# A change to a kernel

A Trainium2 kernel in Tile for eight cores. Each change is traced through the code before it is run; then its result is given, and at the end why.

## The inputs

From the reference program:

~~~python
kernel_name = 'mk_sandwich_d1_jaxref_r4_3758f4'
_drawn_inputs = setup_float32
def setup_float32(seed: int=0):
    np.random.seed(seed)
    _w = jnp.asarray
    def _L0_attn_setup():
        import jax, jax.numpy as jnp
        import numpy as np
        H_HEADS = 16
        SEG = 64
        EPS = 1e-06
        key = jax.random.key(0)
        ks = jax.random.split(key, 6)
        B, T, D = (2, 1024, 256)
        sc = 1.0 / np.sqrt(D)
        return {'x': jax.random.normal(ks[0], (B, T, D), jnp.float32), 'norm_w': jnp.ones((D,), jnp.float32), 'Wq': jax.random.normal(ks[1], (D, D), jnp.float32) * sc, 'Wk': jax.random.normal(ks[2], (D, D), jnp.float32) * sc, 'Wv': jax.random.normal(ks[3], (D, D), jnp.float32) * sc, 'Wo': jax.random.normal(ks[4], (D, D), jnp.float32) * sc, 'Wu': jax.random.normal(ks[5], (D, D), jnp.float32) * sc}
    _L0_attn_in = _L0_attn_setup()
    def _L0_ffn_setup():
        import jax, jax.numpy as jnp
        import numpy as np
        H = 256
        I = 256
        E = 16
        K = 4
        LIMIT = 7.0
        ALPHA = 1.702
        EPS = 1e-05
        key = jax.random.key(0)
        ks = jax.random.split(key, 8)
        x = jax.random.normal(ks[0], (2, 128, H), dtype=jnp.float32)
        norm_scale = jnp.ones((H,), dtype=jnp.float32)
        wg = jax.random.normal(ks[1], (H, E), dtype=jnp.float32) * 0.02
        bg = jax.random.normal(ks[2], (E,), dtype=jnp.float32) * 0.02
        w1 = jax.random.normal(ks[3], (E, H, 2 * I), dtype=jnp.float32) * 0.02
        b1 = jax.random.normal(ks[4], (E, 2 * I), dtype=jnp.float32) * 0.02
        w2 = jax.random.normal(ks[5], (E, I, H), dtype=jnp.float32) * 0.02
        b2 = jax.random.normal(ks[6], (E, H), dtype=jnp.float32) * 0.02
        return {'x': x, 'norm_scale': norm_scale, 'wg': wg, 'bg': bg, 'w1': w1, 'b1': b1, 'w2': w2, 'b2': b2}
    _L0_ffn_in = _L0_ffn_setup()
    _d = {'L0_attn_x': _L0_attn_in['x'], 'L0_attn_norm_w': _L0_attn_in['norm_w'], 'L0_attn_Wq': _L0_attn_in['Wq'], 'L0_attn_Wk': _L0_attn_in['Wk'], 'L0_attn_Wv': _L0_attn_in['Wv'], 'L0_attn_Wo': _L0_attn_in['Wo'], 'L0_attn_Wu': _L0_attn_in['Wu'], 'L0_ffn_norm_scale': _L0_ffn_in['norm_scale'], 'L0_ffn_wg': _L0_ffn_in['wg'], 'L0_ffn_bg': _L0_ffn_in['bg'], 'L0_ffn_w1': _L0_ffn_in['w1'], 'L0_ffn_b1': _L0_ffn_in['b1'], 'L0_ffn_w2': _L0_ffn_in['w2'], 'L0_ffn_b2': _L0_ffn_in['b2']}
    _x0 = _d['L0_attn_x']
    _d['L0_attn_x'] = jax.random.normal(jax.random.fold_in(jax.random.key(0), 1), (2, 2048, 256), dtype=_x0.dtype)
    del _x0
    return _d
def setup_float32(seed=0):
    import zlib
    import numpy as np
    out = dict(_drawn_inputs(seed))
    spreads = {'L0_attn_norm_w': (1.0, 0.2), 'L0_ffn_norm_scale': (1.0, 0.6)}
    factors = {'L0_attn_Wu': 4.224,
     'L0_ffn_wg': 4.835,
     'L0_ffn_bg': 8.0,
     'L0_ffn_w1': 4.676,
     'L0_ffn_b1': 8.0,
     'L0_ffn_w2': 4.537,
     'L0_ffn_b2': 26.988}
    for name, (base, spread) in spreads.items():
        noise = np.random.default_rng([zlib.crc32(name.encode()), seed]).standard_normal(out[name].shape)
        drawn = base * np.exp(spread * noise) if base else spread * noise
        out[name] = jnp.asarray(drawn.astype(out[name].dtype))
    for name, factor in factors.items():
        out[name] = (out[name] * factor).astype(out[name].dtype)
    return out
def setup_inputs():
    return {k: jnp.asarray(v).astype(jnp.bfloat16) for k, v in setup_float32(0).items()}
~~~

## The kernel

This version passes the check below. Parts that the changes do not touch are left out, as marked.

~~~python
import math
import ml_dtypes
import numpy as np
import concourse.bass as bass
from concourse import mybir
BF = mybir.dt.bfloat16
F32 = mybir.dt.float32
A = mybir.ActivationFunctionType
O = mybir.AluOpType
X = mybir.AxisListType.X
G8 = [list(range(8))]
BIG = 1.0e30
ALPHA = 1.702
# ... lines 14 to 19 stand in the diff
    p = np.arange(128)
    ident = np.eye(128)
    tri = (p[:, None] <= p[None, :]).astype(np.float32)
    sel8 = (p[:, None] // 16 == np.arange(8)[None, :]).astype(np.float32)
    seg = (p[:, None] // 64 == np.arange(2)[None, :]).astype(np.float32) / 64.0
    par = ((p[:, None] // 16) % 2).astype(np.float32)
    m34 = np.concatenate([np.repeat(1 - par, 17, axis=1), np.repeat(par, 17, axis=1)], axis=1)
    cb = np.concatenate([ident, tri, sel8, seg, m34], axis=1).astype(ml_dtypes.bfloat16)
    same = (p[:, None] // 64) == (p[None, :] // 64)
    mcur = ((p[None, :] <= p[:, None]) & same) / ((p[:, None] % 64 + 1) * 16.0)
    nh = np.full((128, 4), -0.5)
    d0 = np.ones((128, 32))
    eps = np.tile(np.array([[1e-5, 1e-5 * 1e-6, 1e-5 * 1e-5]]), (128, 1))
    cf = np.concatenate([mcur, 1 - par, par, nh, d0, eps], axis=1).astype(np.float32)
    tab = np.zeros((8, 128, 128), np.float32)
    tb = np.zeros((8, 128, 20), np.float32)
    n = np.arange(32)
    for c in range(8):
        q = c % 4
        for t in range(4):
# ... lines 40 to 46 left out
def kernel(tc, ins, outs):
    nc = tc.nc
    V, S, P, T, D = nc.vector, nc.scalar, nc.gpsimd, nc.tensor, nc.sync
# ... lines 50 to 55 left out
    gt_d = [nc.dram_tensor("gate_rows%d" % c, [16, 128 * len(ch)], BF) for c, ch in enumerate(CHUNKS)]
# ... lines 57 to 59 left out
        tc.add_manual_dep(i.ins, w.ins.name, mybir.DependencyInfo(mybir.DependencyClass.Sync, mybir.DependencyReason.DATA), reason="later")
    with tc.sbuf_pool(name="sb", bufs=1) as sb, tc.psum_pool(name="ps", bufs=6) as pp, tc.psum_pool(name="pc", bufs=1) as pcc:
        def t_(shape, dt, name, bufs=None, tag=None):
# ... lines 63 to 80 left out
        D.dma_start(out=x[0][:], in_=xv[0])
        S.dma_start(out=x[1][:], in_=xv[1])
        D.dma_start(out=cb[:], in_=cb_d[:, :])
        D.dma_start(out=cf[:], in_=cf_d[:, :])
# ... lines 85 to 88 left out
        ldw("k", S)
        ldw("v", D)
        nwr = t_([2, 128], BF, "nwr")
        S.dma_start(out=nwr[:], in_=ins["L0_attn_norm_w"].rearrange("(o p) -> o p", o=2))
        ldw("u", D)
        ldw("q", S)
        ldw("o", D)
        D.dma_start(out=tab[:], in_=tab_d[bass.ds(pid, 1)].rearrange("a p f -> (a p) f"))
        D.dma_start(out=tbb[:], in_=tb_d[bass.ds(pid, 1)].rearrange("a p f -> (a p) f"))
# ... lines 98 to 118 left out
        bb = t_([128, 32], F32, "bb")
        P.memset(one1[:], 1.0)
# ... lines 121 to 163 left out
        at = [t_([128, 16, 128], BF, "at%d" % j, bufs=4, tag="at4") for j in range(4)]
        Sb = t_([128, 32, 34], BF, "Sb")
        STr = t_([128, 2, 4, 128], BF, "STr")
        STz = t_([32, 2, 128], BF, "STz")
        pre = t_([128, 4, 2, 17], BF, "pre")
        stt = [t_([128, 2, 8, 17], BF, "stt%d" % j) for j in range(4)]
        rdn = [t_([128, 16], F32, "rdn%d" % j) for j in range(4)]
        NC = len(CHUNKS)
        CW_ = [len(ch) for ch in CHUNKS]
        NW = [128 * w for w in CW_]
        def tc_(f, dt, name):
            return [t_(f(w), dt, name + str(c)) for c, w in enumerate(CW_)]
        att = t_([128, 4, 256], BF, "att")
        x1 = t_([128, 4, 256], F32, "xres")
        x1c = t_([128, 4, 256], F32, "x1c")
        yb = t_([128, 4, 256], BF, "yb")
        ob = t_([128, 4, 256], BF, "ob")
        attT = tc_(lambda w: [128, 2, 128 * w], BF, "attT")
        hl = tc_(lambda w: [128, 2, w, 256], BF, "hl")
        hiT = tc_(lambda w: [128, 2, 128 * w], BF, "hiT")
# ... lines 184 to 189 stand in the diff
        mv4 = tc_(lambda w: [128, w, 2], F32, "mv4")
        r2 = tc_(lambda w: [128, w], F32, "r2")
        r3 = tc_(lambda w: [128, 2, w], F32, "r3")
        r4 = tc_(lambda w: [128, w], F32, "r4")
        sh = tc_(lambda w: [128, w], F32, "sh")
        lg = tc_(lambda w: [128, w, 16], F32, "lg")
        t8 = tc_(lambda w: [128, w, 8], F32, "t8")
        rmx = tc_(lambda w: [128, w], F32, "rmx")
        rep = tc_(lambda w: [128, w, 16], F32, "rep")
        ex = tc_(lambda w: [128, w, 16], F32, "ex")
        en = tc_(lambda w: [128, w, 16], F32, "en")
        gs = tc_(lambda w: [128, w], F32, "gs")
        zw = t_([128, 512], BF, "zw")
        one_f = t_([1, 1], F32, "one_f")
        trib = tri.unsqueeze(1).to_broadcast([128, 4, 128])
        hidx = {}
        for half in range(2):
            for pr in range(2):
                for g in range(4):
                    hidx[half * 8 + g * 2 + pr] = g * 4 + half * 2 + pr
# ... lines 210 to 218 stand in the diff
        boost = [0.0]
        def task(alts, r="", w="", c="", new="", pri=None, lat=0.0):
            tasks.append(dict(bst=boost[0], alts=alts, r=r.split(), w=w.split(), c=c.split(), new=new.split(), pri=pri, lat=lat, i=len(tasks)))
            for k in c.split():
                left[k] = left.get(k, 0) + 1
            return tasks[-1]
        def t1(e, d, fn, **kw):
            return task([(e, d, fn)], **kw)
        def B(key):
            if key not in tl:
                tl[key] = pf(key)
            return tl[key]
        def Bb(key):
            if key not in tl:
                tl[key] = pb(key)
            return tl[key]
        def N(key, shape, dt, tag):
            if key not in tl:
                tl[key] = t_(shape, dt, key, bufs=CAP[tag], tag=tag)
            return tl[key]
        def H(key):
            if key not in tl:
                tl[key] = pcc.tile([128, 2, 256], F32, name=key, tag="acc%d" % (int(key[-1]) % 2))
            return tl[key]
# ... lines 243 to 249 left out
        def copy2(dst, src, da, dd):
            return [("D", dd, lambda: V.tensor_copy(dst(), src())), ("A", da, lambda: S.copy(dst(), src()))]
        def rsq(dst, var, pairs, name, w):
            tmp = t_([128, len(pairs), w], F32, name)
            def f1():
                for i, (eps, scale) in enumerate(pairs):
                    V.tensor_scalar(tmp[:, i], var, scale, eps, op0=O.mult, op1=O.add)
            def f2():
                P.tensor_tensor(dst, tmp[:].rearrange("p a b -> p (a b)"), nhalf[:, 0:w * len(pairs)], op=O.pow)
# ... lines 259 to 270 left out
        def norm(s, dst, k, name):
            def f():
                for j in range(2):
                    V.tensor_scalar(dst[s][:, j], x[s][:, j], mv1[s][:, j, 0:1], r1[s][:, k, j:j + 1], op0=O.subtract, op1=O.mult)
            t1("D", 0.56, f, r="r1%d x%d" % (s, s), w=name + str(s))
        def transp(s, src, dst, name, rk, wk, pri=None, f=FA, w=2):
            def mm():
                p_ = Bb(name)
# ... lines 279 to 281 left out
            t1("E", pe(256 * w, 2 * w, f), mm, r=rk + " cb", w="b:" + name, new="b:" + name)
            task(copy2(lambda: fl(dst), lambda: Bb(name)[:, 0:256 * w], 0.04 + 0.22 * w, 0.07 + 0.13 * w), r="b:" + name, w=wk)
        t1("P", 0.5, lambda: P.memset(zw[:], 0.0), w="zw")
        def tblload():
            P.memset(one_f[:], 0.0)
        t1("P", 0.1, tblload, w="one_f")
        t1("A", 1.4, lambda: S.activation(one_f[:], one_f[:], A.Exp), w="one_f")
        def memva():
            for s in range(2):
                P.memset(va[s][:, :, :, 16:17], 1.0)
        t1("P", 0.3, memva, w="va1")
# ... lines 293 to 295 left out
        t1("E", 2.56, warm, r="zw", new="b:warm", w="b:warm")
# ... lines 297 to 299 left out
        t1("D", 0.9, getpid, w="b4", pri=500)
        for s in range(2):
# ... lines 302 to 307 left out
            t1("P", 0.98, f2, r="t1%d cf" % s, w="r1%d" % s)
        def nwt():
            T.transpose(Bb("pnw")[:, 0:2], nwr[:], ident[0:2, 0:2])
        t1("E", 0.1, nwt, r="nwr cb", w="b:pnw", new="b:pnw")
        t1("A", 0.1, lambda: S.copy(nw[:], Bb("pnw")[:, 0:2]), r="b:pnw", w="nw")
        def wtr(key, w, off, stride):
            for o in range(2):
                for dh in range(2):
                    c = off + dh * stride + o * 128
                    T.transpose(Bb(key)[:, c:c + 128], wn[w][:, o, dh * 128:dh * 128 + 128], ident)
        t1("E", 0.4, lambda: wtr("pwk", "k", 0, 512), r="wk cb", c="b:pwk", new="b:pwk")
        t1("E", 0.4, lambda: wtr("pwk", "v", 256, 512), r="wv cb", c="b:pwk")
        for dh in range(2):
            t1("A", 0.57, lambda dh=dh: S.activation(wkvT[:, dh].rearrange("p a b -> p (a b)"), Bb("pwk")[:, dh * 512:dh * 512 + 512], A.Copy, scale=nw[:, dh:dh + 1]), r="b:pwk nw", w="wkvT%d" % dh)
# ... lines 322 to 329 left out
        def kv_act(j):
            e_ = N("e%d" % j, [128, 256], F32, "e")
            S.activation(e_[:], B("kv%d" % j)[:, 0:256], A.Relu, scale=-1.0)
            S.activation(e_[:], e_[:], A.Exp, scale=-1.0)
        for j in range(4):
            s, jj = j // 2, j % 2
            t1("E", 0.5, lambda j=j: kv_mm(j), r="xnT%d wkvT0 wkvT1" % s, w="b:kv%d" % j, new="b:kv%d" % j)
            t1("A", 0.7, lambda j=j: kv_act(j), r="b:kv%d" % j, w="e:%d" % j, new="e:%d" % j)
            task(copy2(lambda s=s, jj=jj: va[s][:, jj, :, 0:16], lambda j=j: B("kv%d" % j)[:, 256:512].rearrange("p (h v) -> p h v", h=16), 0.45, 0.33), r="b:kv%d va1" % j, w="va%d" % (10 + j))
            t1("D", 0.34, lambda s=s, jj=jj, j=j: V.scalar_tensor_tensor(pk[s][:, jj], B("kv%d" % j)[:, 0:256], 0.0, tl["e%d" % j][:], op0=O.max, op1=O.add), r="b:kv%d e:%d" % (j, j), w="pk%d" % j)
# ... lines 340 to 347 left out
        t1("E", 0.25, pm1, r="a0 a1 cb", w="b:pm", new="b:pm")
        task(copy2(lambda: mT[:].rearrange("p a b -> p (a b)"), lambda: B("pm")[:, 0:16], 0.1, 0.08), r="b:pm", w="mT")
        t1("E", 0.1, pm2, r="mT wu", w="b:pm")
        task(copy2(lambda: vm[:].rearrange("p a b -> p (a b)"), lambda: B("pm")[:, 16:32], 0.1, 0.08), r="b:pm", w="vm")
        gates = {}
        def gather(dst, src, key):
            with tc.collective(replica_groups=G8, shared_outs=[dst[:]], sems=1) as cc:
                (recv,) = cc.sems
                inc = cc.remote_dma_broadcast_einops(dst[:], src, remote_sem=recv, repeat="R p f -> S p R f")
                gates[key] = cc.wait_inc(recv, inc, acquire=[dst[:]])
        t1("P", 0.1, lambda: gather(agm, vm[:].rearrange("p a b -> p (a b)"), "m"), r="vm", w="agm", lat=2.0)
# ... lines 359 to 366 left out
        for j in range(4):
            t1("E", 0.3, lambda j=j: s_mm(j), r="pk%d va%d" % (j, 10 + j), c="b:pS0 b:pS1", new="b:pS0 b:pS1" if j == 0 else "")
        pv = lambda b: B("pS%d" % b)[:, 0:272].rearrange("p (a c) -> p a c", c=34)
        def s_a():
            for q in range(2):
                S.activation(tmpS[1][:, :, 17 * q:17 * q + 17], pv(1)[:, :, 17 * q:17 * q + 17], A.Copy, scale=par[q])
        def s_b(b):
            tv = tmpS[b][:].rearrange("p (j a) c -> p j a c", a=2)
            V.tensor_tensor(Sm[:, :, b], tv[:, :, :, 0:17], tv[:, :, :, 17:34], op=O.add)
        t1("D", 0.35, lambda: V.tensor_tensor(tmpS[0][:], pv(0), m34.unsqueeze(1).to_broadcast([128, 8, 34]), op=O.mult), r="b:pS0", w="tmpS0")
        t1("A", 0.55, s_a, r="b:pS1", w="tmpS1")
# ... lines 378 to 383 left out
        t1("P", 0.1, gs_, r="Sm0 Sm1", w="ags", lat=4.2)
        t1("E", 0.4, lambda: wtr("pwq", "q", 0, 256), r="wq cb", w="b:pwq", new="b:pwq")
        def wqs():
            for dh in range(2):
                S.activation(wqT[:, dh], Bb("pwq")[:, dh * 256:dh * 256 + 256], A.Copy, scale=nw[:, dh:dh + 1])
        def wqd():
            for dh in range(2):
                V.tensor_scalar(wqT[:, dh], Bb("pwq")[:, dh * 256:dh * 256 + 256], nw[:, dh:dh + 1], None, op0=O.mult)
        task([("A", 0.72, wqs), ("D", 0.52, wqd)], r="b:pwq nw", w="wqT")
        t1("E", 0.4, lambda: wtr("pwo", "o", 0, 256), r="wo cb", w="b:pwo", new="b:pwo")
        task(copy2(lambda: woT[:].rearrange("p a b -> p (a b)"), lambda: Bb("pwo")[:, 0:512], 0.48, 0.33), r="b:pwo", w="woT")
# ... lines 395 to 398 left out
        def q_act(s):
            rq = N("rq%d" % s, [128, 512], F32, "rq")
            S.activation(rq[:], B("pq%d" % s)[:], A.Relu, scale=-1.0)
            S.activation(rq[:], rq[:], A.Exp, scale=-1.0)
# ... lines 403 to 410 left out
        def cur_el(s):
            pcm = t_([128, 2, 128], F32, "pcm%d" % s, bufs=1, tag="pcm")
            V.tensor_tensor(pcm[:], B("psc%d" % s)[:, 0:256].rearrange("p (j s) -> p j s", j=2), mcur.unsqueeze(1).to_broadcast([128, 2, 128]), op=O.mult)
            V.tensor_reduce(scw[s][:, :, 32], pcm[:], axis=X, op=O.add)
# ... lines 415 to 419 left out
        def sm_el(s):
            V.scalar_tensor_tensor(scw[s][:, :, 0:32], B("psd%d" % s)[:, 0:64].rearrange("p (j n) -> p j n", j=2), 1.0 / 16.0, tab[:, s * 64:s * 64 + 64].rearrange("p (j n) -> p j n", j=2), op0=O.mult, op1=O.add)
            V.tensor_reduce(smx[s][:], scw[s][:], axis=X, op=O.max, negate=True)
        def sm_exp(s):
            for jj in range(2):
                S.activation(scw[s][:, jj], scw[s][:, jj], A.Exp, bias=smx[s][:, jj:jj + 1], accum_out=sms[s][:, jj:jj + 1])
        def sm_scan(s):
            for jj in range(2):
                V.tensor_tensor_scan(Gs[s][:, jj], d0, scw[s][:, jj, 31::-1], 0.0, op0=O.mult, op1=O.add)
            V.reciprocal(sms[s][:], sms[s][:])
            for jj in range(2):
                V.tensor_scalar(Gr[s][:, jj], Gs[s][:, jj, ::-1].unsqueeze(1).to_broadcast([128, 4, 32]), sms[s][:, jj:jj + 1], None, op0=O.mult)
        def sm_gc(s):
            V.tensor_tensor(gc[:, 2 * s:2 * s + 2], scw[s][:, :, 32], sms[s][:], op=O.mult)
            V.tensor_tensor(srg[s][:], r1[s][:, 1], gc[:, 2 * s:2 * s + 2], op=O.mult)
        def g_mm(s):
            for jj in range(2):
                T.transpose(Bb("pG%d" % s)[:, jj * 128:jj * 128 + 128], Gr[s][:, jj].rearrange("p r n -> p (r n)"), ident)
        def agf(s, jj, E_):
            E_.tensor_scalar(ag[:, 2 * s + jj], x[s][:, jj], mv1[s][:, jj, 0:1], srg[s][:, jj:jj + 1], op0=O.subtract, op1=O.mult)
        t1("D", 0.1, lambda: V.tensor_copy(vma[:], agm[:, bass.ds(reg["b4"], 4), :]), r="agm b4", w="vma")
        t1("D", 0.4, lambda: V.tensor_copy(Sb[:].rearrange("p n f -> p (n f)").rearrange("p (c f) -> p c f", c=4), ags[:, bass.ds(reg["b4"], 4), :]), r="ags b4", w="Sb")
        for s in range(2):
            S_ = str(s)
            transp(s, lambda s=s: a[s], aT[s], "paT" + S_, "a" + S_, "aT" + S_)
            t1("E", 0.7, lambda s=s: w_mm(s), r="wu aT" + S_, w="b:pwT" + S_, new="b:pwT" + S_)
            task(copy2(lambda s=s: fl(wT[s]), lambda s=s: B("pwT%d" % s)[:], 0.48, 0.6), r="b:pwT" + S_, w="wT" + S_)
            t1("E", 0.35, lambda s=s: cur_mm(s), r="aT%d wT%d" % (s, s), w="b:psc" + S_, new="b:psc" + S_)
            t1("D", 0.8, lambda s=s: cur_el(s), r="cf b:psc" + S_, w="scu" + S_)
            t1("E", 0.12, lambda s=s: sm_mm(s), r="vma aT" + S_, w="b:psd" + S_, new="b:psd" + S_)
            t1("D", 0.42, lambda s=s: sm_el(s), r="tab b:psd%d scu%d" % (s, s), w="scw%d smx%d" % (s, s))
            t1("A", 0.62, lambda s=s: sm_exp(s), r="smx" + S_, w="scw%d sms%d" % (s, s))
            t1("D", 0.85, lambda s=s: sm_scan(s), r="cf scw" + S_, w="sms%d Gr%d" % (s, s))
            t1("E", 0.2, lambda s=s: g_mm(s), r="Gr" + S_, w="b:pG" + S_, new="b:pG" + S_)
            task(copy2(lambda s=s: GT[:, s * 256:s * 256 + 256], lambda s=s: Bb("pG%d" % s)[:, 0:256], 0.26, 0.2), r="b:pG" + S_, w="GT" + S_)
            t1("D", 0.3, lambda s=s: sm_gc(s), r="scw%d sms%d r1%d" % (s, s, s), w="gc%d" % s)
            for jj in range(2):
                task([("D", 0.26, lambda s=s, jj=jj: agf(s, jj, V)), ("P", 1.19, lambda s=s, jj=jj: agf(s, jj, P))], r="gc%d" % s, w="ag%d" % (2 * s + jj))
            t1("E", 0.6, lambda s=s: q_mm(s), r="wqT xnT" + S_, w="b:pq" + S_, new="b:pq" + S_)
            t1("A", 1.15, lambda s=s: q_act(s), r="b:pq" + S_, w="rq:" + S_, new="rq:" + S_)
            t1("D", 0.6, lambda s=s: V.scalar_tensor_tensor(pqT[:, :, s * 256:s * 256 + 256], B("pq%d" % s)[:].rearrange("p (a b) -> p a b", a=2), 0.0, tl["rq%d" % s][:].rearrange("p (a b) -> p a b", a=2), op0=O.max, op1=O.add), r="b:pq%d rq:%d" % (s, s), w="pqT" + S_)
            def pkt_mm(s=s):
                for jj in range(2):
                    for h in range(2):
                        T.transpose(Bb("pkp%d" % s)[:, h * 256 + jj * 128:h * 256 + jj * 128 + 128], pk[s][:, jj, h * 128:h * 128 + 128], ident)
            t1("E", 0.35, pkt_mm, r="pk%d pk%d" % (2 * s, 2 * s + 1), w="b:pkp" + S_, new="b:pkp" + S_)
            for i in range(2):
                task([("A", 0.57, lambda s=s, i=i: S.activation(pkT[i][:, :, s * 256:s * 256 + 256], Bb("pkp%d" % s)[:, 0:512].rearrange("p (a b) -> p a b", a=2), A.Copy, scale=par[i])),
                      ("D", 0.39, lambda s=s, i=i: V.tensor_scalar(pkT[i][:, :, s * 256:s * 256 + 256], Bb("pkp%d" % s)[:, 0:512].rearrange("p (a b) -> p a b", a=2), par[i], None, op0=O.mult))], r="cf b:pkp" + S_, w="pkT%d%d" % (s, i))
        mode = {}
        def item(key, d, src, other, rk, wk):
            def fv():
                mode[key] = "V"
                V.tensor_tensor(d(), src(), other, op=O.mult)
            def fa():
                S.copy(d(), src())
            def f2(E_):
                E_.tensor_tensor(d(), d(), other, op=O.mult)
            t = task([("D", 0.6, fv, VB), ("A", 0.48, fa)], r=rk, w="mid:" + key)
            t["item"] = key
            t = task([("D", 0.35, lambda: f2(V), DB), ("P", 1.11, lambda: f2(P))], r="mid:" + key, w=wk)
            t["item2"] = key
        def intra_mm(j, gp):
            for g in (2 * gp, 2 * gp + 1):
                p_ = B("pi%d%d" % (j, g))
                for half in range(2):
                    for pr in range(2):
                        c = half * 2 + pr
                        T.matmul(p_[:, c * 128:c * 128 + 128], pkT[pr][32 * g:32 * g + 32, half, j * 128:j * 128 + 128],
# ... lines 489 to 502 left out
        for half in range(2):
            t1("E", 0.5, lambda half=half: states_mm(half), r="Sb cb", w="b:pT%d" % half, new="b:pT%d" % half)
            task(copy2(lambda half=half: STr[:, half], lambda half=half: B("pT%d" % half)[:].rearrange("p (a b) -> p a b", a=4), 0.48, 0.6), r="b:pT%d" % half, w="STr%d" % half)
        t1("E", 0.15, statez_mm, r="Sb cb", w="b:pz", new="b:pz")
        task(copy2(lambda: STz[:].rearrange("p a b -> p (a b)"), lambda: B("pz")[0:32, 0:256], 0.26, 0.35), r="b:pz", w="STz")
        t1("E", 0.4, prefix_mm, r="STr0 STr1 STz tab", w="b:ppre", new="b:ppre")
        for half in range(2):
            task(copy2(lambda half=half: pre[:, :, half, 0:16].rearrange("p j (g v) -> p v g j", g=4), lambda half=half: B("ppre")[:, half * 68:half * 68 + 64].rearrange("p (v g j) -> p v g j", v=4, g=4), 0.12, 0.13), r="b:ppre", w="pre%d" % half)
        t1("D", 0.08, lambda: V.tensor_copy(pre[:, :, :, 16].rearrange("p j a -> p a j"), B("ppre")[:, 0:136].rearrange("p (a c) -> p a c", a=2)[:, :, 64:68]), r="b:ppre", w="pre2")
        def sttf(j, E_):
            E_.tensor_tensor(stt[j][:], pre[:, j].unsqueeze(2).to_broadcast([128, 2, 8, 17]), sel8.unsqueeze(1).unsqueeze(3).to_broadcast([128, 2, 8, 17]), op=O.mult)
        for j in range(4):
            task([("D", 0.35, lambda j=j: sttf(j, V)), ("P", 0.65, lambda j=j: sttf(j, P))], r="pre0 pre1 pre2", w="stt%d" % j)
# ... lines 516 to 524 left out
        def av_el(j):
            avv = B("av%d" % j)[:, 0:272].rearrange("p (h v) -> p h v", v=17)
            V.tensor_scalar(rdn[j][:], avv[:, :, 16], 1e-6, None, op0=O.add)
            V.reciprocal(rdn[j][:], rdn[j][:])
            V.scalar_tensor_tensor(att[:, j].rearrange("p (h v) -> p h v", h=16), avv[:, :, 0:16], gc[:, j:j + 1], rdn[j][:].unsqueeze(2).to_broadcast([128, 16, 16]), op0=O.mult, op1=O.mult)
# ... lines 530 to 543 left out
        def prod(c, half, vp, gp):
            return N("prod%d%d%d%d" % (c, half, vp, gp), [128, 2, 512], BF, "prod")
        def m_sel(c, half, vp, gp):
# ... lines 547 to 549 left out
            for k in range(2):
                vg = 2 * gp + k
                for i in range(nv):
                    v = vg * 4 + vp * nv + i
                    for jj in range(w):
                        T.matmul(H("hr%d" % c)[:, jj, half * 128 + v:half * 128 + 128:16], prod(c, half, vp, gp)[:, k, i * NW[c] + jj * 128:i * NW[c] + jj * 128 + 128], sel8, start=False, stop=(fin and k == 1 and i == nv - 1 and jj == w - 1))
        def attention(c):
            S_ = str(c)
# ... lines 558 to 560 left out
            hs = sorted(set(j // 2 for j in CHUNKS[c]))
            pqk = " ".join("pqT%d" % q for q in hs)
            gtk = " ".join("GT%d" % q for q in hs)
            for j in CHUNKS[c]:
                q = j // 2
                for gp in range(2):
                    ks = ["pi%d%d" % (j, 2 * gp + k) for k in range(2)]
                    t1("E", 0.4, lambda j=j, gp=gp: intra_mm(j, gp), r="pkT%d0 pkT%d1 pqT%d" % (q, q, q), w=" ".join("b:" + k for k in ks), new=" ".join("b:" + k for k in ks))
# ... lines 569 to 572 left out
            for half in range(2):
                for vp in range(w):
                    for gp in range(2):
                        pk_ = "prod:%d%d%d%d" % (c, half, vp, gp)
                        ks = ["m%d%d%d%d" % (c, half, vp, 2 * gp + k) for k in range(2)]
                        t1("E", 0.3, lambda half=half, vp=vp, gp=gp: m_mm(c, half, vp, gp), r="STr%d %s" % (half, gtk), w=" ".join("b:" + k for k in ks), new=" ".join("b:" + k for k in ks) + " " + pk_, c=pk_)
                        for k in range(2):
                            item(ks[k], lambda half=half, vp=vp, gp=gp, k=k: prod(c, half, vp, gp)[:, k].rearrange("p (a t) -> p a t", a=nv), lambda q=ks[k]: B(q)[:].rearrange("p (a t) -> p a t", a=nv),
                                 pqT[:, half, t0:t0 + NW[c]].unsqueeze(1).to_broadcast([128, nv, NW[c]]), pqk + " b:" + ks[k], pk_ + "/" + str(k))
                        t1("E", 0.25, lambda half=half, vp=vp, gp=gp: m_sel(c, half, vp, gp), r=pk_ + "/0 " + pk_ + "/1 " + pk_, c="H%d" % c)
            for j in CHUNKS[c]:
                t1("E", 0.7, lambda j=j: av_mm(j), r=" ".join("at%d%d" % (j, g) for g in range(4)) + " stt%d pqT%d va%d" % (j, j // 2, 10 + j), w="b:av%d" % j, new="b:av%d" % j)
# ... lines 585 to 587 left out
        def chain(c):
            S_ = str(c)
# ... lines 590 to 601 left out
            t1("P", 0.3 + 0.18 * w, f2, r="t2" + S_, w="r2" + S_)
            g3 = bn(lambda: X1, mv3[s], "l3" + S_, w)
            f3, f4 = rsq(r3[s][:].rearrange("p a b -> p (a b)"), mv3[s][:, :, 1], [(1e-10, 1.0 + 1e-5), (1e-5, 1.0)], "t3" + S_, w)
            def a2():
                for jj in range(w):
                    j = t0 + jj
                    V.scalar_tensor_tensor(X1[:, jj], H("hr" + S_)[:, jj], r2[s][:, jj:jj + 1], x[j // 2][:, j % 2], op0=O.mult, op1=O.add)
# ... lines 609 to 611 left out
            t1("P", 0.3 + 0.34 * w, f4, r="t3" + S_, w="r3" + S_)
            def a3():
                xc = N("xc" + S_, [128, 2, 256], F32, "xc")
                for jj in range(w):
                    V.scalar_tensor_tensor(xc[:, jj], X1[:, jj], mv3[s][:, jj, 0:1], nsb[:], op0=O.subtract, op1=O.mult)
            t1("D", 0.4 * w, a3, r="x1%d nsb" % s, w="xc:" + S_, new="xc:" + S_)
            for jj in range(w):
                t1("A", 0.4, lambda jj=jj: S.activation(hl[s][:, 0, jj], tl["xc" + S_][:, jj], A.Copy, scale=r3[s][:, 0, jj:jj + 1]), r="xc:%d r3%d" % (s, s), w="hi%d%d" % (s, jj))
                t1("D", 0.4, lambda jj=jj: V.scalar_tensor_tensor(hl[s][:, 1, jj], tl["xc" + S_][:, jj], r3[s][:, 0, jj:jj + 1], hl[s][:, 0, jj], op0=O.mult, op1=O.subtract), r="xc:%d r3%d hi%d%d" % (s, s, s, jj), w="lo%d%d" % (s, jj))
# ... lines 621 to 630 left out
            t1("E", 0.15 * w, lambda: rt(0), r="hiT%d wg bgr" % s, w="b:plg0" + S_, new="b:plg0" + S_)
            t1("D", 0.1, lambda: V.tensor_copy(en[s][:], B("plg0" + S_)[:, 0:16 * w].rearrange("p (j e) -> p j e", j=w)), r="b:plg0" + S_, w="en" + S_)
            t1("E", 0.13 * w, lambda: rt(1), r="loT%d wg" % s, w="b:plg1" + S_, new="b:plg1" + S_)
            def tp1():
                V.tensor_tensor(lg[s][:], B("plg1" + S_)[:, 0:16 * w].rearrange("p (j e) -> p j e", j=w), en[s][:], op=O.add)
                for jj in range(w):
                    V.max(t8[s][:, jj], lg[s][:, jj])
                V.tensor_scalar(rmx[s][:], t8[s][:, :, 0], -0.5, None, op0=O.mult)
            def tp2():
                for jj in range(w):
                    S.activation(ex[s][:, jj], lg[s][:, jj], A.Tanh, bias=rmx[s][:, jj:jj + 1], scale=0.5)
            def tp3():
                V.memset(t8[s][:, :, 4:8], BIG)
                for jj in range(w):
                    V.match_replace(rep[s][:, jj], t8[s][:, jj], lg[s][:, jj], BIG)
            def tp4():
                V.tensor_scalar(en[s][:], ex[s][:], 1.0, None, op0=O.add)
                V.tensor_scalar(ex[s][:], ex[s][:], -1.0, 1.0, op0=O.mult, op1=O.add)
                V.scalar_tensor_tensor(en[s][:], rep[s][:], BIG, en[s][:], op0=O.is_equal, op1=O.mult)
                V.reciprocal(ex[s][:], ex[s][:])
                V.tensor_tensor(ex[s][:], en[s][:], ex[s][:], op=O.mult)
                V.tensor_reduce(gs[s][:], ex[s][:], axis=X, op=O.add)
                V.reciprocal(gs[s][:], gs[s][:])
                V.tensor_tensor(gtb[s][:], ex[s][:], gs[s][:].unsqueeze(2).to_broadcast([128, w, 16]), op=O.mult)
            t1("D", 0.7, tp1, r="b:plg1%d en%d" % (s, s), w="lg%d rmx%d" % (s, s))
            t1("A", 0.2 * w, tp2, r="lg%d rmx%d" % (s, s), w="exr%d" % s)
            t1("D", 0.35, tp3, r="lg%d" % s, w="rep%d" % s)
            t1("D", 1.55, tp4, r="rep%d exr%d en%d" % (s, s, s), w="gtb%d" % s)
            def gt_mm():
# ... lines 660 to 667 stand in the diff
            t1("E", 0.1 * w, gt_mm, r="gtb" + S_, w="b:pgt" + S_, new="b:pgt" + S_)
            t1("D", 0.2, gdma, r="b:pgt" + S_, w="gT" + S_)
            t1("X", 3.6, lambda: None, r="gT" + S_, w="gB%d" % s)
            t1("D", 0.08, lambda: V.tensor_tensor(sh[s][:], mv2[s][:, :, 0], r2[s][:], op=O.mult), r="r2%d" % s, w="sh%d" % s)
            for jj in range(w):
                t1("P", 1.19, lambda jj=jj: P.tensor_scalar(YB[:, jj], X1[:, jj], mv3[s][:, jj, 0:1], r3[s][:, 1, jj:jj + 1], op0=O.subtract, op1=O.mult), r="x1%d r3%d" % (s, s), w="yb%d%d" % (s, jj), pri=50)
            for jj in range(w):
                t1("P", 0.89, lambda jj=jj: P.tensor_scalar(XC[:, jj], X1[:, jj], sh[s][:, jj:jj + 1], None, op0=O.subtract), r="x1%d sh%d" % (s, s), w="x1c%d%d" % (s, jj), pri=12)
        TAIL = 10.0
        EX = 1.62
        def moe_begin(s):
            w = CW_[s]
            for jj in range(w):
                T.matmul(H("acc%d" % s)[:, jj], ident, yb[:, CHUNKS[s][0] + jj], start=(jj == 0), stop=False)
            for jj in range(w):
                T.matmul(H("acc%d" % s)[:, jj], gT[s][:, jj * 128:jj * 128 + 128], b2s[:], start=False, stop=False)
        def moe(s):
            first = [True]
            w = CW_[s]
            n_ = NW[s]
            p0 = TAIL + MB[s] + sum(8 * EX * q for q in CW_[s + 1:])
            ybk = " ".join("yb%d%d" % (s, q) for q in range(w))
            for e in range(16):
                n = "%d_%d" % (s, e)
                pr = p0 + (16 - e) * EX * w / 2
                def mm(q, h, e=e):
                    for c in range(2):
# ... lines 695 to 720 stand in the diff
                def sec(e=e, n=n):
                    if first[0]:
                        first[0] = False
                        moe_begin(s)
                    fin = last("Q%d" % s)
                    for jj in range(w):
                        for c in range(2):
# ... lines 728 to 743 stand in the diff
            S_ = str(s)
            w = CW_[s]
            t0 = CHUNKS[s][0]
            lastc = s == NC - 1
            g4 = bn(lambda: H("acc" + S_), mv4[s], "l4" + S_, w)
            f1, f2 = rsq(r4[s][:], mv4[s][:, :, 1], [(1e-5, 1.0)], "t4" + S_, w)
            def a1():
                g4()
                f1()
            pr = 9.0 + (40 if not lastc else 0)
            t1("D", 0.2 + 0.45 * w, a1, r="Q" + S_, w="t4" + S_, pri=pr)
            t1("P", 0.3 + 0.18 * w, f2, r="t4" + S_, w="r4" + S_, pri=pr)
            def fin():
                z = N("z" + S_, [128, 2, 256], F32, "xc")
                for jj in range(w):
                    V.tensor_scalar(z[:, jj], H("acc" + S_)[:, jj], mv4[s][:, jj, 0:1], r4[s][:, jj:jj + 1], op0=O.subtract, op1=O.mult)
                    V.tensor_tensor(ob[:, t0 + jj], z[:, jj], x1c[:, t0 + jj], op=O.add)
            t1("D", 0.7 * w, fin, r="Q%d r4%d %s" % (s, s, " ".join("x1c%d%d" % (s, q) for q in range(w))), w="ob%s BK%s" % (S_, S_), new="xc:z" + S_, c="xc:z" + S_, pri=pr)
            def send():
                ev = t_([128, 8, 256 * w], BF, "ev" + S_, bufs=1, tag="ev")
                gather(ev, ob[:, t0:t0 + w].rearrange("p j d -> p (j d)"), "o" + S_)
                for b in range(2):
                    for q in range(4):
                        D.dma_start(out=out[b, q * 512 + t0 * 128:q * 512 + (t0 + w) * 128].rearrange("(j p) d -> p j d", p=128), in_=ev[:, b * 4 + q].rearrange("p (j d) -> p j d", j=w))
            t1("P", 0.1, send, r="ob" + S_, pri=pr)
        def b1m():
            T.transpose(Bb("pb1")[:, 0:32], b1r[:, 0:256:2], ident[0:32, 0:32])
# ... lines 771 to 777 stand in the diff
            boost[0] = AB[c]
            attention(c)
            chain(c)
            boost[0] = 0.0
            if c > 0:
                moe(c - 1)
                tail(c - 1)
        moe(NC - 1)
        tail(NC - 1)
        for t in tasks:
            t["pred"] = {}
        lw, lr, lc, users = {}, {}, {}, {}
        for t in tasks:
            def dep(o):
                if o is not t:
                    t["pred"][o["i"]] = o
            for k in t["r"]:
                for o in lc.get(k, []):
                    dep(o)
                if k in lw:
# ... lines 798 to 805 left out
                    dep(lw[k])
                for o in lr.get(k, []) + lc.get(k, []):
                    dep(o)
            for k in t["r"]:
                lr.setdefault(k, []).append(t)
            for k in t["c"]:
                lc.setdefault(k, []).append(t)
            for k in t["w"]:
                lw[k], lr[k], lc[k] = t, [], []
            for k in set(q.split("/")[0] for q in t["r"] + t["w"] + t["c"]):
                if ":" in k:
                    users[k] = users.get(k, 0) + 1
        succ = {t["i"]: [] for t in tasks}
        for t in tasks:
            for o in t["pred"].values():
                succ[o["i"]].append(t)
        for t in reversed(tasks):
            bl = max([q["P"] for q in succ[t["i"]]] + [0.0]) + min(q[1] for q in t["alts"]) + 0.2 + t["lat"]
            t["P"] = t["pri"] if t["pri"] is not None else bl
            t["key"] = t["P"] + t["bst"]
        free = {"E": 9.7, "A": 9.7, "D": 9.7, "P": 9.7}
        cap = {k: [9.7] * v for k, v in CAP.items()}
        lastuse = {}
        npred = {t["i"]: len(t["pred"]) for t in tasks}
        rdy = [t for t in tasks if not t["pred"]]
        order = []
        modes = {}
        def ready_time(t, e):
            v = 9.7
            for k in t["r"]:
                v = max(v, avail.get(k, 0.0))
            for o in t["pred"].values():
                v = max(v, o["end"] + (0.1 if o["eng"] == e else 0.2) + o["lat"])
            return v
        def slot_time(t):
            need, v = {}, 9.7
            for k in t["new"]:
                p_ = k.split(":")[0]
                need[p_] = need.get(p_, 0) + 1
            for p_, q in need.items():
                if len(cap[p_]) < q:
                    return None
                v = max(v, sorted(cap[p_])[q - 1] + 0.2)
            return v
        while rdy:
            best = None
            cands = []
            for t in rdy:
                alts = t["alts"]
                sl = slot_time(t)
                if t.get("item2") and modes[t["item2"]] == "D":
                    alts = [("N", 0.0, None)]
                opts = []
                for e, d, fn, *bias in alts:
                    if e in ("X", "N"):
                        st = ready_time(t, e)
                    else:
                        st = max(free[e], ready_time(t, e), sl or 0.0)
                    fin = st + d + (ADD if t.get("item") and e == "A" else 0.0) + (bias[0] if bias else 0.0)
                    opts.append((fin, st, e, d, fn))
# ... lines 866 to 868 left out
                    cands.append((st, t, e, d, fn, False))
                else:
                    cands.append((st, t, e, d, fn, True))
            ok = [c for c in cands if c[5]]
            if not ok:
                raise RuntimeError("no schedulable task")
            m = min(c[0] for c in ok)
            e0 = min(ok, key=lambda c: c[0])[2]
            pool = [c for c in ok if c[2] == e0 and c[0] <= m + 0.12]
            blocked = [c for c in cands if not c[5] and c[0] <= m + 0.12]
            if blocked and e0 == "E":
                bp = max(c[1]["key"] for c in blocked)
                keep = [c for c in pool if c[1]["key"] >= bp or not c[1]["new"]]
                if keep:
                    pool = keep
            st, t, e, d, fn, _ = max(pool, key=lambda c: (c[1]["key"], -c[1]["i"]))
            rdy.remove(t)
            t["eng"], t["start"], t["end"] = e, st, st + d
            if e in free:
                free[e] = st + d
            if t.get("item"):
                modes[t["item"]] = e
            for k in t["new"]:
                cap[k.split(":")[0]].sort()
                cap[k.split(":")[0]].pop(0)
            order.append((st, len(order), t, fn))
            for k in set(q.split("/")[0] for q in t["r"] + t["w"] + t["c"]):
                if ":" in k:
                    users[k] -= 1
                    lastuse[k] = max(lastuse.get(k, 0.0), t["end"])
                    if users[k] == 0 and k.split(":")[0] in CAP:
                        cap[k.split(":")[0]].append(lastuse[k])
            for q in succ[t["i"]]:
                npred[q["i"]] -= 1
                if npred[q["i"]] == 0:
                    rdy.append(q)
        order.sort(key=lambda q: (q[0], q[1]))
        load_moe(0, 2)
        with tc.manual_schedule(engines={mybir.EngineType.PE, mybir.EngineType.Activation, mybir.EngineType.DVE, mybir.EngineType.Pool}):
            for st, _, t, fn in order:
                if fn is not None:
                    fn()
~~~

## The check

Each version is built for the chip and then run in the instruction-level simulator with its race detector on. The run must end, and the outputs must be finite and agree with the reference within bounds. A version can fail by a data race, a semaphore race, a deadlock, NaN or inf, wrong values, a read of memory that it has not written, or a refusal by the build. The simulator fills memory that was never written with NaN and refuses most reads of bytes that still belong to an earlier tile. Tile gives a tile its slot at its first write; tiles of one tag take their slots in the order in which the code first writes them, while other ready work may be reordered; a deadlock over slots is found when the kernel is built.

## Change 1, to the kernel above

~~~diff
--- before.py
+++ after.py
@@ -14,6 +14,7 @@
 LIMIT = 7.0
 CHUNKS = ((0,), (1, 2), (3,))
 C7 = ALPHA * LIMIT / (1.0 + math.exp(-ALPHA * LIMIT))
+KB = C7 / (1.0 + LIMIT)
 def input_shard_spec():
     return {"L0_attn_x": ("core_a", ("core_b", "hbm"), None)}
 def _consts():
@@ -184,6 +185,7 @@
         loT = tc_(lambda w: [128, 2, 128 * w], BF, "loT")
         gtb = tc_(lambda w: [128, w, 16], BF, "gtb")
         gT = tc_(lambda w: [16, 128 * w], BF, "gT")
+        gU = tc_(lambda w: [16, 128 * w], BF, "gU")
         gB = tc_(lambda w: [128, 16, 128 * w], BF, "gB")
         mv2 = tc_(lambda w: [128, w, 2], F32, "mv2")
         mv3 = tc_(lambda w: [128, w, 2], F32, "mv3")
@@ -210,9 +212,9 @@
         def fl(t):
             return t[:].rearrange("p a b -> p (a b)")
         ENG = {"D": V, "A": S, "P": P}
-        LB, P1D, P2D, VB, DB, ADD = 0.3, 0.0, 1.0, 0.0, 0.5, 0.55
-        MB, AB, QB = (0.0, 0.0, 0.0), (0.0, 0.0, 0.0), 1.0
-        CAP = {"b": 6, "prod": 3, "sA": 4, "sB": 4, "sP": 8, "xc": 2, "rq": 2, "e": 2}
+        LB, P1D, P2D, VB, DB, ADD = 0.16, 0.7, 3.47, -0.13, 0.1, 0.2
+        MB, AB, QB = (4.5, 0.2, -0.7), (41.5, -3.3, -2.6), 11.6
+        CAP = {"b": 6, "prod": 3, "sA": 4, "sP": 8, "xc": 2, "rq": 2, "e": 2}
         tasks = []
         tl = {}
         left = {}
@@ -660,8 +662,9 @@
                 for jj in range(w):
                     T.transpose(Bb("pgt" + S_)[0:16, jj * 128:jj * 128 + 128], gtb[s][:, jj], ident)
             def gdma():
+                V.tensor_scalar(gU[s][:], Bb("pgt" + S_)[0:16, 0:128 * w], 1.0 / (ALPHA * KB), None, op0=O.mult)
                 V.tensor_copy(gT[s][:], Bb("pgt" + S_)[0:16, 0:128 * w])
-                D.dma_start(out=gt_d[s][:, :], in_=gT[s][:])
+                D.dma_start(out=gt_d[s][:, :], in_=gU[s][:])
                 for q in range(2 * w):
                     n = 16 // (2 * w)
                     D.dma_start(out=gB[s][:, n * q:n * q + n], in_=gt_d[s][n * q:n * q + n, :].partition_broadcast(128))
@@ -695,26 +698,23 @@
                         for k in range(2):
                             T.matmul(h[:, c * n_:c * n_ + n_], w1[:, e, k, c * 256 + q:c * 256 + 256:2], hiT[s][:, k], start=(k == 0), stop=(k == 1))
                 def silu(e=e, n=n):
-                    sA = N("sA" + n, [128, 512], BF, "sA")
+                    sA = N("sA" + n, [128, 1024], BF, "sA")
                     for c in range(2):
                         S.activation(sA[:, c * n_:c * n_ + n_], B("hA" + n)[:, c * n_:c * n_ + n_], A.Silu, bias=ba[:, e * 2 + c:e * 2 + c + 1], scale=ALPHA)
                 def lin_a(e=e, n=n):
-                    sB = N("sB" + n, [128, 512], BF, "sB")
+                    sB = N("sA" + n, [128, 1024], BF, "sA")[:, 2 * n_:4 * n_]
                     for c in range(2):
-                        S.activation(sB[:, c * n_:c * n_ + n_], B("hB" + n)[:, c * n_:c * n_ + n_], A.Identity, bias=bb[:, e * 2 + c:e * 2 + c + 1], scale=1.0 / ALPHA)
+                        S.activation(sB[:, c * n_:c * n_ + n_], B("hB" + n)[:, c * n_:c * n_ + n_], A.Identity, bias=bb[:, e * 2 + c:e * 2 + c + 1], scale=KB)
                 def lin_d(e=e, n=n):
-                    sB = N("sB" + n, [128, 512], BF, "sB")
+                    sB = N("sA" + n, [128, 1024], BF, "sA")[:, 2 * n_:4 * n_]
                     for c in range(2):
-                        V.tensor_scalar(sB[:, c * n_:c * n_ + n_], B("hB" + n)[:, c * n_:c * n_ + n_], 1.0 / ALPHA, bb[:, e * 2 + c:e * 2 + c + 1], op0=O.mult, op1=O.add)
-                def mina(n=n):
-                    sA = tl["sA" + n][:, 0:2 * n_]
-                    V.tensor_scalar(sA, sA, C7, None, op0=O.min)
-                def clip(n=n):
-                    sB = tl["sB" + n][:, 0:2 * n_]
-                    V.tensor_scalar(sB, sB, (1.0 - LIMIT) / ALPHA, (1.0 + LIMIT) / ALPHA, op0=O.max, op1=O.min)
+                        V.tensor_scalar(sB[:, c * n_:c * n_ + n_], B("hB" + n)[:, c * n_:c * n_ + n_], KB, bb[:, e * 2 + c:e * 2 + c + 1], op0=O.mult, op1=O.add)
+                def clamp(n=n):
+                    sA = tl["sA" + n][:, 0:4 * n_]
+                    V.tensor_scalar(sA, sA, KB * (1.0 - LIMIT), C7, op0=O.max, op1=O.min)
                 def p1(E_, n=n):
                     sP = N("sP" + n, [128, 512], BF, "sP")
-                    E_.tensor_tensor(sP[:, 0:2 * n_], tl["sA" + n][:, 0:2 * n_], tl["sB" + n][:, 0:2 * n_], op=O.mult)
+                    E_.tensor_tensor(sP[:, 0:2 * n_], tl["sA" + n][:, 0:2 * n_], tl["sA" + n][:, 2 * n_:4 * n_], op=O.mult)
                 def p2(E_, e=e, n=n):
                     sP = tl["sP" + n][:, 0:2 * n_].rearrange("p (c t) -> p c t", c=2)
                     E_.tensor_tensor(sP, sP, gB[s][:, e].unsqueeze(1).to_broadcast([128, 2, n_]), op=O.mult)
@@ -728,16 +728,15 @@
                             T.matmul(H("acc%d" % s)[:, jj], tl["sP" + n][:, c * n_ + jj * 128:c * n_ + jj * 128 + 128], w2[:, e, c], start=False, stop=(fin and c == 1 and jj == w - 1))
                 dA = 0.30 + 0.22 * w
                 dD = 0.24 + 0.29 * w
-                dt = 0.06 + 0.07 * w
+                dt = 0.06 + 0.135 * w
                 dm = 0.07 + 0.14 * w
                 dp = 0.555 * w
                 t1("E", pe(512 * w, 4, FM), lambda mm=mm, n=n: mm(0, B("hA" + n)), r="W%d hiT%d" % (e, s), w="b:hA" + n, new="b:hA" + n, pri=pr)
-                t1("A", dA, silu, r="b:hA%s bab" % n, w="sA:" + n, new="sA:" + n, pri=pr)
-                t1("D", dt, mina, r="sA:" + n, w="sA:" + n, pri=pr)
+                t1("A", dA + (1.3 if s == 0 and e == 0 else 0.0), silu, r="b:hA%s bab" % n, w="sA:%s/0" % n, c="sA:" + n, new="sA:" + n, pri=pr)
                 t1("E", pe(512 * w, 4, FM), lambda mm=mm, n=n: mm(1, B("hB" + n)), r="W%d hiT%d" % (e, s), w="b:hB" + n, new="b:hB" + n, pri=pr - 0.1)
-                task([("A", dA, lin_a), ("D", dD, lin_d, LB)], r="b:hB%s bab" % n, w="sB:" + n, new="sB:" + n, pri=pr)
-                t1("D", dt, clip, r="sB:" + n, w="sB:" + n, pri=pr)
-                task([("D", dm, lambda p1=p1: p1(V), P1D), ("P", dp, lambda p1=p1: p1(P))], r="sA:%s sB:%s" % (n, n), w="sP:" + n, new="sP:" + n, pri=pr)
+                task([("A", dA, lin_a), ("D", dD, lin_d, LB)], r="b:hB%s bab" % n, w="sA:%s/1" % n, c="sA:" + n, pri=pr)
+                t1("D", dt, clamp, r="sA:%s/0 sA:%s/1 sA:%s" % (n, n, n), w="sA:%s/2" % n, pri=pr)
+                task([("D", dm, lambda p1=p1: p1(V), P1D), ("P", dp, lambda p1=p1: p1(P))], r="sA:%s/2" % n, w="sP:" + n, new="sP:" + n, pri=pr)
                 task([("P", dp, lambda p2=p2: p2(P)), ("D", dm, lambda p2=p2: p2(V), P2D)], r="gB%d sP:%s" % (s, n), w="sP:" + n, pri=pr)
                 t1("E", pe(512 * w, 4, FM), sec, r="sP:%s %s gT%d x1%d" % (n, ybk, s, s), c="Q%d" % s, pri=pr + QB)
         def tail(s):
@@ -771,7 +770,7 @@
             T.transpose(Bb("pb1")[:, 32:64], b1r[:, 1:256:2], ident[0:32, 0:32])
         def b1e():
             V.tensor_scalar(ba[:], Bb("pb1")[:, 0:32], ALPHA, None, op0=O.mult)
-            V.tensor_scalar(bb[:], Bb("pb1")[:, 32:64], 1.0, 1.0 / ALPHA, op0=O.add, op1=O.mult)
+            V.tensor_scalar(bb[:], Bb("pb1")[:, 32:64], 1.0, KB, op0=O.add, op1=O.mult)
         t1("E", 0.15, b1m, r="b1r cb", w="b:pb1", new="b:pb1", pri=75)
         t1("D", 0.25, b1e, r="b:pb1", w="bab", pri=75)
         for c in range(NC):
~~~

### Trace

1. The diff, hunk by hunk.
 - `KB = C7 / (1.0 + LIMIT)` is a new Python constant.
 - `gU` is a new set of SBUF tiles, [16, 128w] BF.
 - The bias constants, `MB`, `AB` and `QB` change; the `"sB"` entry of `CAP` goes.
 - `gdma` writes `gU` from PSUM as well as `gT`, and the DMA into `gt_d` now reads `gU`.
 - `sA` grows to [128, 1024]; the linear half moves into columns 2n_ to 4n_; `mina` and `clip` merge into `clamp`; `p1` reads both halves of one tile.
 - The task keys become `sA:n/0`, `/1`, `/2` with a shared `c="sA:n"`; only `silu` carries `new`.
 - `bb` is scaled by `KB`.

2. Numbers first. C7 = 11.914/(1+e^-11.914), about 11.9139, so KB is about 1.48924. The linear half is KB·h + (b+1)·KB = KB(h+b+1), since `bb` is built with `op0=O.add, op1=O.mult` using 1.0 and KB. Its old bounds, (1-7)/ALPHA and 8/ALPHA, become -6·KB = -8.935 and 8·KB = C7 = 11.914. `clamp` uses exactly `KB * (1.0 - LIMIT)` and `C7`.

3. Does the new lower bound damage the silu half? Silu never falls below about -0.279, far above -8.935, so the max leaves it alone, and the min is the old C7. One instruction with two common bounds therefore gives both results.

4. Scale of the product: it was silu·lin/ALPHA and is now silu·lin·KB, larger by ALPHA·KB. `p2` multiplies by `gB`, which now comes from `gU` = gate/(ALPHA·KB), about gate/2.535. The factors cancel. The bias matmul in `moe_begin` keeps `gT`, which is written unscaled, and so `b2` receives the right gate. The extra rounding is one bf16 rounding of the gate, about 2^-9 relative, in place of an exact copy. That is the size of the other bf16 steps in the expert path.

5. `gdma`: who writes `gU` before the DMA? `V.tensor_scalar(gU[s][:], Bb("pgt" + S_)[0:16, 0:128 * w], ...)` writes all 16 × 128w elements, for w=1 and w=2. VectorE may read PSUM at any dtype aligned to its element, the Trainium skill's PSUM page states, and both tiles start at partition 0. Tile records the VectorE write and the DMA read, so the DMA waits. Both PSUM reads run on VectorE under one task key `b:pgt`, with no second engine brought in.

6. Widths in the expert tile. Chunks 0 and 2 (w=1): n_=128; silu writes columns 0-127 and 128-255, lin writes 256-383 and 384-511, and `clamp` covers 0-511. Chunk 1 (w=2): n_=256; silu fills 0-511, lin 512-1023, clamp 0-1023. Every byte read has been written; columns 512-1023 stay unwritten for w=1 but are never read. `p1` writes `sP` columns 0 to 2n_, at most 512. The two inputs of `p1` start in the same quadrant, so the Vector hang condition is absent.

7. Space: four slots of 2048 bytes replace four of 1024 for `sA` plus four of 1024 for `sB`. `gU` adds 256+512+256 = 1024 bytes a partition before padding. The growth is small, and the full total cannot be formed from the printed lines.

8. Does any reader of the tile miss its writer? `clamp` has r = `sA:n/0`, `sA:n/1` and `sA:n`; it depends on silu through `/0` and on lin through `/1`, and again through `lc`. `p1` reads `sA:n/2`, written by clamp. Tile itself also tracks the bytes, so the order of silu and lin on two engines is no race. Silu (ScalarE) reads bank `hA` and lin bank `hB`, which are distinct `b` tiles.

9. Scheduler bookkeeping: `users` counts `q.split("/")[0]`, so `sA:n` has four users: silu, lin, clamp, p1. It reaches zero at p1's end, as all four are decremented, and `cap["sA"]` gets one slot back for the one taken. No `new` key with prefix `sB` remains, so the missing `CAP` entry is not looked up in printed code.

10. Can lin run before silu? Both are `c` on one key, and the `c` dependency loop lies in left-out lines 798 to 805. The `pS` pattern (`new` only for j==0) shows the same use. If `c` members are unordered, lin may create the tile through `N(...)` first; either function makes the same shape, tag and name. So the tile object is consistent whichever comes first.

11. The consequence for slots: lin has no `new`, so `slot_time` does not hold it back. If four `sA` tiles are live, silu of a fifth expert is refused, yet lin of that expert may be ordered and write a fifth tile. Suppose experts 8 to 11 hold the slots because `sP` (8) is full while `gB` is still on its way (3.6 in `X`). Lin of expert 12 would then wait on p1 of expert 8. On DVE, with p1(8) later on DVE, that closes a cycle; on ScalarE, or with p1 on Pool, it need not.

12. How near is this? It needs 12 experts past `hB` before `p2` of expert 0 ends. For w=1 an expert costs 0.52 on ScalarE for silu, plus 0.52 or 0.53 for lin, 0.195 clamp and 0.21 p1, about 0.7 per expert with ScalarE and DVE shared perfectly, so 12 experts need over 8 time units. The `gB` path after `hiT` is router work plus tp1 (0.7), tp2 (0.2), tp3, tp4 (1.55), gT (0.2) and 3.6, roughly 7 to 8, and that work uses DVE too, as does attention of the next chunk. So the overrun seems just out of reach but is not excluded by a line. With w=2, each expert costs 2.2 shared, so 12 need 13 units, which is further away.

13. In steady state, Pool's `p2` costs 1.11 at w=2 against about 1.1 per engine for ScalarE and DVE; `P2D` of 3.47 sends `p2` to DVE once Pool lags about three items, and `QB` = 11.6 drains `sec` early. So `sP` should not stay full.

14. The boosts and biases alter order and the choice among a task's engines; dependencies and `cap` checks still govern the PSUM `b` slots. The two accumulator tags keep their task keys as printed.

15. Weighing: arithmetic, widths, operands and keys close. The riskiest access is lin's write into a tile whose slot only silu reserves; that is a possible deadlock on an unlucky schedule, with the rates of step 12 arguing against it. The clamp read closes with `r="sA:%s/0 sA:%s/1 sA:%s"`. The forecast is a pass, with deadlock as the main alternative.

Verdict before the run: it passes the check (chance of passing: 73 in 100).

### Result

The version deadlocked.

~~~text
concourse.bass_interp.DeadlockException: Deadlock detected!
Tile sA0_11_1419 (needed by I-1420, InstActivation from kernel.py::707) is waiting for a slot of tag 'sA' of pool 'sb' (bufs=4); all of that tag's slots are held by sA0_10_1391, sA0_7_1343, sA0_8_1373, sA0_9_1379.
Tile hA0_13_1432 (needed by I-1433, InstMatmult from kernel.py::699) is waiting for a slot of tag 'b' of pool 'ps' (bufs=6); all of that tag's slots are held by hA0_10_1360, hA0_11_1394, hA0_12_1407, hA0_9_1336, hB0_11_1400, hB0_12_1422.
If the tiles on a line above must be live at the same time, raise bufs= for their tag or give some of them another tag.
Core 0, ins I-1421, InstActivation from kernel.py::707 deadlocked waiting for instruction I-1420, InstActivation from kernel.py::707 to start in instruction I-1421
Core 0, ins I-1428, InstActivation from kernel.py::703 deadlocked waiting for instruction I-1421, InstActivation from kernel.py::707 to start in instruction I-1428
Core 0, ins I-1429, InstActivation from kernel.py::703 deadlocked waiting for instruction I-1428, InstActivation from kernel.py::703 to start in instruction I-1429
Core 0, ins I-1434, InstMatmult from kernel.py::699 deadlocked waiting for instruction I-1433, InstMatmult from kernel.py::699 to start in instruction I-1434
Core 0, ins I-1435, InstMatmult from kernel.py::699 deadlocked waiting for instruction I-1434, InstMatmult from kernel.py::699 to start in instruction I-1435
Core 0, ins I-1439, InstActivation from kernel.py::703 deadlocked waiting for instruction I-1429, InstActivation from kernel.py::703 to start in instruction I-1439
Core 0, ins I-1441, InstTensorScalarPtr from kernel.py::714 deadlocked waiting for instruction I-1
~~~

## Trying a fix

Step 11: `lin_a` of expert 11 (I-1420, line 707) needs `sA0_11` while `sA0_7` to `sA0_10` hold all four slots, and silu activations (line 703) queue behind it. A repair must order each linear half after the `silu` that reserves its slot.

~~~diff
--- before.py
+++ after.py
@@ -735,5 +735,5 @@
                 t1("A", dA + (1.3 if s == 0 and e == 0 else 0.0), silu, r="b:hA%s bab" % n, w="sA:%s/0" % n, c="sA:" + n, new="sA:" + n, pri=pr)
                 t1("E", pe(512 * w, 4, FM), lambda mm=mm, n=n: mm(1, B("hB" + n)), r="W%d hiT%d" % (e, s), w="b:hB" + n, new="b:hB" + n, pri=pr - 0.1)
-                task([("A", dA, lin_a), ("D", dD, lin_d, LB)], r="b:hB%s bab" % n, w="sA:%s/1" % n, c="sA:" + n, pri=pr)
+                task([("A", dA, lin_a), ("D", dD, lin_d, LB)], r="b:hB%s bab sA:%s/0" % (n, n), w="sA:%s/1" % n, c="sA:" + n, pri=pr)
                 t1("D", dt, clamp, r="sA:%s/0 sA:%s/1 sA:%s" % (n, n, n), w="sA:%s/2" % n, pri=pr)
                 task([("D", dm, lambda p1=p1: p1(V), P1D), ("P", dp, lambda p1=p1: p1(P))], r="sA:%s/2" % n, w="sP:" + n, new="sP:" + n, pri=pr)
~~~

Reading `sA:n/0` makes `silu` a predecessor, so the slot is counted before either half writes. The base key still has four users, and the released slot comes back once. The new risk is that `hB` tiles live longer in the six `b` slots, but those are counted too and `hA` of an expert ranks above its `hB`. A second fault in the reordered schedule remains possible but unlikely. Chance of passing: 88 in 100.

The patched version passed the check.

The run confirms that ordering each linear half after its `silu` ends this deadlock in the check; the patched version was not run on a chip. The patch cures the fault but adds more order than needed: the halves fill disjoint columns, and lin can no longer be ordered first. "A repair must order each linear half" is too strong: `slot_time` and the `cap` pop could instead charge the slot once, to whichever half comes first.

## Why change 1 failed

The deciding rule is in the section on the check: a slot is given at first write. The tag `sA` has only the four slots that `CAP` gives it through `bufs=CAP[tag]`. `slot_time` and the `cap` pop act on `new` alone, so the model holds only if the task that carries it is placed no later than the first write of the tile. It may be the writer itself or a task ordered before it, as the matmul task that carries `pk_` in `new` is for the `prod` tiles. Before the change the first writer carried it: lin opened its own `sB` tile with `new="sB:" + n`, and silu opened `sA` with its own `new`.

On a chip. The build stops while the instructions are being ordered, so no program exists and nothing reaches a chip.

The trace in hindsight. Step 11 reached the mechanism, "lin has no `new`, so `slot_time` does not hold it back". It then took up only the case in which four slots stay held because `sP` is full while `gB` travels, and step 12 built on that with "It needs 12 experts past `hB` before `p2` of expert 0 ends".

That requirement of step 12 is false, and the message refutes it. `sA0_7` and the three tiles after it are still held, so `p1` has finished for at most seven experts of chunk 0, and no tile is reported as waiting for one of the eight `sP` slots.

Neither step considered that some of the four live tiles may themselves have been opened by a lin ahead of its silu, uncounted. The message shows two of them: `hA0_9` and `hA0_10` are still held for their silus, yet `sA0_9` and `sA0_10` already have slots. The statement that with four live tiles "silu of a fifth expert is refused" is therefore false: `cap` counts the silus placed, not the live tiles. The tiles that the order needs open at once can then exceed four with no full `sP`. Step 11 also set the ScalarE case aside as one that need not close a cycle, yet the lin that blocked is on ScalarE.

Step 9's balance, one slot back for one taken, holds for the model only: the pop comes at silu, and the real slot may be gone earlier. Following the lost `new` to the pop under `for k in t["new"]:` as well would have shown the overcommitment. Step 15 then let the rough rates outweigh a missing guard.

To carry over. When two tiles are merged into one in a kernel that counts pool slots itself, check that the slot is charged no later than the merged tile's first write, whichever task that turns out to be: charge the first writer, or order every writer after the task that is charged. Do not let estimated rates stand in for that check.
